# A change to a kernel

A Trainium2 kernel in raw Bass. Each change is traced through the code before it is run; then its result is given, and at the end why.

## The inputs

From the reference program:

~~~python
kernel_name = 'mk_macaron_d1_jaxref_r4_5ff95c'
~~~

The reference program's inputs, by name, type and shape:

~~~text
L0_attn_x: float32 [4, 2048, 256]
L0_attn_W_q: float32 [256, 256]
L0_attn_W_k: float32 [256, 256]
L0_attn_W_v: float32 [256, 256]
L0_attn_W_g: float32 [256, 256]
L0_attn_W_o: float32 [256, 256]
L0_attn_log_decay: float32 [256]
L0_ffn_norm_g: float32 [256]
L0_ffn_norm_b: float32 [256]
L0_ffn_slot_g: float32 [256]
L0_ffn_slot_b: float32 [256]
L0_ffn_scale: float32 [1]
L0_ffn_slot_embeds: float32 [16, 64, 256]
L0_ffn_Wg: float32 [16, 256, 512]
L0_ffn_bg: float32 [16, 512]
L0_ffn_Wu: float32 [16, 256, 512]
L0_ffn_bu: float32 [16, 512]
L0_ffn_Wd: float32 [16, 512, 256]
L0_ffn_bd: float32 [16, 256]
~~~

## The kernel

This version passes the check below. Parts that the changes do not touch are left out, as marked.

~~~python
import math
from collections import namedtuple
from contextlib import ExitStack
import concourse.bass as bass
from concourse import mybir
F32 = mybir.dt.float32
F32R = mybir.dt.float32r
ALU = mybir.AluOpType
ACT = mybir.ActivationFunctionType
AX_X = mybir.AxisListType.X
P = 128
B, T, D = 4, 2048, 256
E, S, F = 16, 64, 512
CHUNK = 32
EPS = 1e-5
KD = D // P
KF = F // P
SL = E * S
NSC = SL // P
GT = 4
GN = GT * P
NG = T // GN
BANK = 512
HB = SL // BANK
DMA = 16
AT_SLOTS = 34624
AT_ROW_MAX = AT_SLOTS + 4 * KD * SL * B
AT_LOGITS = AT_ROW_MAX + 4 * B * NG * GT
AT_EXP = AT_LOGITS + 4 * NG * NSC * GN
AT_PARTS = AT_EXP + 4 * NSC * GN + 28672
AT_SMALL = AT_PARTS + 32768
LOGITS_GROUP = 4 * NSC * GN
class Scope:
# ... lines 34 to 36 left out
    def sb(self, name, shape, dt=F32):
        return self.ctx.enter_context(self.nc.sbuf_tensor(self.tag + name, shape, dt))
    def ps(self, name, shape):
        return self.ctx.enter_context(self.nc.psum_tensor(self.tag + name, shape, F32))
    def sem(self, name):
        self.named[name] = self.nc.alloc_semaphore(self.tag + name)
        self.sems.append(self.named[name])
        return self.named[name]
# ... lines 45 to 48 left out
class Stage:
    def __init__(self, al, tag):
        self.al, self.tag, self.named = al, tag, {}
    def sb(self, name, shape, offset, dt=F32):
        return self.al.nc.alloc_sbuf_tensor_at(self.al.tag + self.tag + name, shape, dt, offset=offset)
    def row(self, offset, *tensors):
        made = []
        for name, shape, dt in tensors:
            made.append(self.sb(name, shape, offset, dt))
            offset += -(-4 * math.prod(shape[1:]) // 32) * 32
        return made
    def sem(self, name):
        self.named[name] = self.al.sem(self.tag + name)
        return self.named[name]
    def __getitem__(self, name):
        return self.named[name]
def rd(ap):
    return ap.bitcast(F32)
def dve_wait(dve, c, sem, value):
    dve.wait_ge(sem, value)
    dve.memset(c["dve_carrier"][:, :], 0.0)
def pool_wait(pool, c, sem, value, col=0):
    pool.wait_ge(sem, value)
    pool.tensor_tensor(c["pool_carrier"][:, col:col + 1], c["minus_half"][:, 0:1], c["minus_half"][:, 0:1], ALU.add)
def token_places(al, tag):
    st = Stage(al, tag)
    place = AT_EXP + 4 * NSC * GN
    xin = st.row(place, *((f"xin{i}", [P, GT, D], F32) for i in range(2)))
    xT_hi = st.row(place + 12288, *((f"xT_hi{i}", [P, KD, GN], F32R) for i in range(2)))
    xT_lo = st.row(place + 20480, *((f"xT_lo{i}", [P, KD, GN], F32R) for i in range(2)))
    stats0, stats1, mv0, mv1, var_eps0, var_eps1, rstd0, rstd1 = st.row(
        AT_SMALL, ("stats0", [P, GT, 6], F32), ("stats1", [P, GT, 6], F32), ("mv0", [P, GT, 2], F32), ("mv1", [P, GT, 2], F32),
        ("var_eps0", [P, GT], F32), ("var_eps1", [P, GT], F32), ("rstd0", [P, GT], F32), ("rstd1", [P, GT], F32))
    return Tokens(xin, xT_hi, xT_lo, (stats0, stats1), (mv0, mv1), (var_eps0, var_eps1), (rstd0, rstd1))
def first_tokens(al, c, tag, tk, x_in, banks):
    x_g = x_in.rearrange("b (g p t) d -> (b g) p t d", g=NG, t=GT)
    loaded = [al.sem(f"{tag}loaded{i}") for i in range(2)]
    stats_done, mv_done, var_done, rstd_done, xn_done, tr_done, hi_done, lo_done = (
        al.sem(tag + n) for n in ("stats_done", "mv_done", "var_done", "rstd_done", "xn_done", "tr_done", "hi_done", "lo_done"))
    def load(sp, i):
        sp.dma_start(tk.xin[i][:, :, :], x_g[i]).then_inc(loaded[i], DMA)
    def all_loaded(sp):
        for s in loaded:
            sp.wait_ge(s, DMA)
    def statistics(dve):
        dve.wait_ge(loaded[0], DMA)
        for t in range(GT):
            dve.bn_stats(tk.stats[0][:, t, :], tk.xin[0][:, t, :]).then_inc(stats_done, 1)
        dve_wait(dve, c, stats_done, GT)
        for t in range(GT):
            dve.bn_aggr(tk.mv[0][:, t, :], tk.stats[0][:, t, :]).then_inc(mv_done, 1)
    def scale(pool):
        pool_wait(pool, c, mv_done, GT)
        pool.tensor_scalar(tk.var_eps[0][:, :], tk.mv[0][:, :, 1], 1.0 + EPS, EPS * EPS, ALU.mult, ALU.add).then_inc(var_done, 1)
        pool.wait_ge(var_done, 1)
        pool.tensor_tensor(tk.rstd[0][:, :], tk.var_eps[0][:, :], c["minus_half"][:, 0:GT], ALU.pow).then_inc(rstd_done, 1)
    def normalize(dve):
        dve.wait_ge(rstd_done, 1)
        dve.wait_ge(mv_done, GT)
        for t in range(GT):
            dve.tensor_scalar(tk.xin[0][:, t, :], tk.xin[0][:, t, :], tk.mv[0][:, t, 0:1], tk.rstd[0][:, t:t + 1],
                              ALU.subtract, ALU.mult).then_inc(xn_done, 1)
    def transpose(pe):
        pe.wait_ge(xn_done, GT)
        for k in range(KD):
            for t in range(GT):
                mm = pe.transpose(banks[k][:, t * P:(t + 1) * P], tk.xin[0][:, t, k * P:(k + 1) * P], c["ident"][:, :])
            mm.then_inc(tr_done, 1)
# ... lines 117 to 126 left out
        al = Scope(nc, ctx, "su_")
        emb, scale = al.sb("emb", [P, NSC, D]), al.sb("scale", [P, 1])
        columns, both = al.sb("columns", [P, 2, KD]), al.sb("both", [P, 2, KD])
        gains, offsets, scaled_gain = al.sb("gains", [P, KD]), al.sb("offsets", [P, KD]), al.sb("scaled_gain", [P, KD])
        shift_all = al.sb("shift_all", [P, 1])
        plain, weights = al.sb("plain", [P, KD, SL]), al.sb("weights", [P, KD, SL])
        bias_rows = al.sb("bias_rows", [E * KF, 2, P])
        stats, mv = al.sb("stats", [P, NSC, 6]), al.sb("mv", [P, NSC, 2])
        var_eps, rstd = al.sb("var_eps", [P, NSC]), al.sb("rstd", [P, NSC])
        banks = [al.ps(f"bank{i}", [P, BANK]) for i in range(8)]
# ... lines 137 to 141 left out
        stats_done, mv_done, var_done, rstd_done = (al.sem(n) for n in ("stats_done", "mv_done", "var_done", "rstd_done"))
        emb_done, shift_mm, all_out, shift_done = (al.sem(n) for n in ("emb_done", "shift_mm", "all_out", "shift_done"))
        tr_done, plain_done, weights_done, hi_done, lo_done = (
            al.sem(n) for n in ("tr_done", "plain_done", "weights_done", "hi_done", "lo_done"))
# ... lines 146 to 149 left out
        block = ctx.enter_context(nc.Block())
# ... lines 151 to 181 left out
            pool.tensor_tensor(rstd[:, :], var_eps[:, :], c["minus_half"][:, 0:NSC], ALU.pow).then_inc(rstd_done, 1)
# ... lines 183 to 268 left out
    xin, xT_hi, xT_lo, stats, mv, var_eps, rstd = tk
# ... lines 270 to 281 left out
    xT = al.sb("xT", [P, KD, GN], AT_SMALL + 2048)
    ps_l, ps_t, ps_s = banks[0:2], banks[2:4], banks[4:8]
    x_loaded = [al.sem(f"x_loaded{i}") for i in range(2)]
# ... lines 285 to 287 left out
    stats_done, mv_done, var_done, rstd_done = (al.sem(n) for n in ("stats_done", "mv_done", "var_done", "rstd_done"))
    xn_by_act, minus_done, offset_done = al.sem("xn_by_act"), al.sem("minus_done"), al.sem("offset_done")
    xn_done, chunk_max, row_tr, row_max_done = (al.sem(n) for n in ("xn_done", "chunk_max", "row_tr", "row_max_done"))
    scaled, slots_done, last_slots_done = al.sem("scaled"), al.sem("slots_done"), al.sem("last_slots_done")
    xT_tr, xT_hi_done = al.sem("xT_tr"), al.sem("xT_hi_done")
# ... lines 293 to 298 left out
    LAST = B * NG - 1
# ... lines 300 to 333 left out
        x_g = x_in.rearrange("b (g p t) d -> (b g) p t d", g=NG, t=GT)
# ... lines 335 to 387 left out
        def norm_scale(i, par):
            pool_wait(pool, c, mv_done, GT * (i + 1))
            pool.tensor_scalar(var_eps[par][:, :], mv[par][:, :, 1], 1.0 + EPS, EPS * EPS,
                               ALU.mult, ALU.add).then_inc(var_done, 1)
            pool.wait_ge(var_done, i + 1)
            pool.tensor_tensor(rstd[par][:, :], var_eps[par][:, :], c["minus_half"][:, 0:GT],
                               ALU.pow).then_inc(rstd_done, 1)
# ... lines 395 to 452 left out
        for s, count in ((lo_by_dve, KD), (stats_done, GT), (mv_done, GT), (xn_done, 1), (tsum_done, 1), (e_lo_done, 1), (scaled, 3)):
            dve.sem_inc(s, count)
        def token_stats(i, par):
            if not (isinstance(i, int) and i < 2):
                dve.wait_ge(x_loaded[par], DMA * (i // 2))
            for t in range(GT):
                dve.bn_stats(stats[par][:, t, :], xin[par][:, t, :]).then_inc(stats_done, 1)
            dve_wait(dve, c, stats_done, GT * (i + 1))
            for t in range(GT):
                dve.bn_aggr(mv[par][:, t, :], stats[par][:, t, :]).then_inc(mv_done, 1)
# ... lines 463 to 499 left out
        def normalize(i):
            dve.wait_ge(rstd_done, i + 1)
            dve.wait_ge(mv_done, GT * (i + 1))
            for t in range(GT):
                last = dve.tensor_scalar(xin[i][:, t, :], xin[i][:, t, :], mv[i][:, t, 0:1],
                                         rstd[i][:, t:t + 1], ALU.subtract, ALU.mult)
            last.then_inc(xn_done, 1)
# ... lines 507 to 605 left out
        def normalize(b, g, par, tiles=range(GT)):
# ... lines 607 to 634 left out
                def tokens_hi(*parts):
                    if fill and exists(b, g, 1):
                        for k in parts or range(KD):
                            transposed_hi(i + 1, (g + 1) % 2, k, pool_makes_lo(b, g))
# ... lines 639 to 721 left out
        def transpose_tokens(i, par, b, g):
            wait_normalized(pe, i, b, g)
            for k in range(KD):
                for t in range(GT):
                    mm = pe.transpose(ps_t[k][:, t * P:(t + 1) * P], xin[par][:, t, k * P:(k + 1) * P],
                                      c["ident"][:, :])
                mm.then_inc(xT_tr, 1)
# ... lines 729 to 745 left out
        def transpose_exp(j, g, t, fill, halves=range(HB)):
# ... lines 747 to 863 left out
def expert_stage(nc, c, al, banks, route, combine, prm, slots, eout, neg_row_max, max_rows_dram):
# ... lines 865 to 871 left out
    raw = {n: (raw0[i], raw1[i]) for i, n in enumerate("gud")}
# ... lines 873 to 881 left out
    max_parts, max_rows = al.row(AT_PARTS + 30720, ("max_parts", [P, 2, B * NG * GT], F32R), ("max_rows", [P, P], F32))
    ps_h, ps_o, ps_m = banks[0:4], banks[4:6], banks[6]
    max_hi_done, max_lo_done, max_tr, max_out, max_stored = (
        al.sem(n) for n in ("max_hi_done", "max_lo_done", "max_tr", "max_out", "max_stored"))
# ... lines 886 to 988 left out
        def weights_hi(e, pair, q):
            act.wait_ge(gate_up_loaded[q], 2 * DMA * (pair + 1))
            act.wait_ge(hidden_mm, KF * (e - 1))
            for n in "gu":
                act.activation(hi[n][q][:, :, :], raw[n][q][:, :, :], ACT.Copy).then_inc(gate_up_hi, 1)
            slots_hi(act, e, q)
# ... lines 995 to 1061 left out
    def pe_program(pe):
# ... lines 1063 to 1104 left out
            emit(pair, False)
        emit(E // 2 - 1, True)
# ... lines 1107 to 1113 stand in the diff
    BY_POOL = (0, 2, 4, 6)
    BY_DVE = tuple(sc for sc in range(NSC) if sc not in BY_POOL)
# ... lines 1116 to 1125 left out
    xin0, xin1, xout0, xout1 = al.row(AT_LOGITS + 2 * LOGITS_GROUP, *((n, [P, GT, D], F32) for n in ("xin0", "xin1", "xout0", "xout1")))
    xin, xout = (xin0, xin1), (xout0, xout1)
    eo = al.sb("eo", [P, 2, NSC, W], AT_SLOTS, F32R)
    max_rows = [al.sb("max_rows0", [P, GN], first_place + 16384, F32R), al.sb("max_rows1", [P, GN], AT_EXP + 16384, F32R)]
    ones = al.sb("ones", [P, P], first_place + 18432, F32R)
    half_inv = [al.sb(f"half_inv{t}", [P, 1], first_place + 18944 + 32 * t) for t in range(GT)]
    ps_y, ps_e, ps_r = banks[0:4], (banks[7], banks[4]), (banks[6], banks[5])
# ... lines 1133 to 1139 stand in the diff
    (ones_done, max_mm, shifted, exp_done, hi_done, lo_by_dve, lo_by_pool,
     inv_done, chunk_used, mixed, finished, twos_done, eo_hi_first, eo_hi_done, eo_first,
     eo_lo_done, half_read) = (al.sem(n) for n in names)
    LAST = B * NG - 1
# ... lines 1144 to 1147 left out
        emit(B - 1)
    def exists(b, g, ahead):
# ... lines 1150 to 1155 stand in the diff
    def load_max_rows(sp, n, par):
        sp.dma_start(rd(max_rows[par][0:2, :]), max_rows_dram[:, n, :]).then_inc(rows_loaded[par], DMA)
# ... lines 1158 to 1170 left out
        for sc in range(begin, end):
# ... lines 1172 to 1181 left out
    def sp_program(sp):
        x_g = x_in.rearrange("b (g p t) d -> (b g) p t d", g=NG, t=GT)
# ... lines 1184 to 1198 left out
        def emit(b):
            for g in range(NG):
                i = b * NG + g
                if known(b, g) >= 1:
# ... lines 1203 to 1208 stand in the diff
                    for h in range(2):
                        sp.wait_ge(lo_by_pool, len(BY_POOL) * i + (h + 1) * len(BY_POOL) // 2)
                        sp.sem_inc(half_read, 1)
                        sp.wait_ge(exp_done, NSC * i + (h + 1) * NSC // 2)
# ... lines 1213 to 1220 stand in the diff
            pool.tensor_tensor(e_lo[:, sc, :], lt[par][:, sc, :], rd(e_hi[:, sc, :]),
                               ALU.subtract).then_inc(lo_by_pool, 1)
        def first_slot_out(sc):
            pool_wait(pool, c, experts["eout_done"], 1 + 2 * B * (sc + 1))
# ... lines 1225 to 1234 left out
        for sc in range(NSC - 1):
            first_slot_out(sc)
        pool.wait_ge(experts["hidden_mm"], KF * (E - 1))
        def emit(b):
            for g in range(NG):
                i = b * NG + g
                for m, sc in enumerate(BY_POOL):
                    lo_part(i, g % 2, sc)
                    if known(b, g) == 0 and m == 1:
                        first_slot_out(NSC - 1)
# ... lines 1245 to 1250 stand in the diff
            dve.wait_ge(hi_done, NSC * n + sc + 1)
            dve.tensor_tensor(e_lo[:, sc, :], ps_e[BY_DVE.index(sc) % 2][:, :], rd(e_hi[:, sc, :]),
                              ALU.subtract).then_inc(lo_by_dve, 1)
# ... lines 1254 to 1263 left out
        for sc in range(NSC):
# ... lines 1265 to 1268 left out
        def emit(b):
            for g in range(NG):
                i = b * NG + g
                n = known(b, g)
                for sc in range(NSC):
# ... lines 1274 to 1278 left out
                        lo_part(i + nxt, (g + nxt) % 2, (sc + LO_AHEAD) % NSC)
# ... lines 1280 to 1285 stand in the diff
            act.activation(eo[:, par, sc, 0:D], eout[:, b, sc, :], ACT.Copy).then_inc(eo_hi_done, 1)
        def exponential(n, par, sc, first):
            act.wait_ge(shifted, NSC * n + sc + 1)
# ... lines 1289 to 1310 left out
        def emit(b):
            for g in range(NG):
                i = b * NG + g
                for sc in range(NSC):
# ... lines 1315 to 1318 left out
                    if exists(b, 0, NG) and sc == TAIL - 1:
                        if g == 0 and known(b, g) > 0:
# ... lines 1321 to 1326 stand in the diff
            tile = slice(t * P, (t + 1) * P)
# ... lines 1328 to 1339 left out
        def emit(b):
            for g in range(NG):
# ... lines 1342 to 1345 left out
                for sc in range(TAIL + 1):
# ... lines 1347 to 1357 left out
                        mm.then_inc(chunk_used, 1)
# ... lines 1359 to 1364 stand in the diff
                    for sc in range(TAIL + 1, NSC):
                        if t == 0:
                            pe.wait_ge(hi_done, NSC * i + sc + 1)
# ... lines 1368 to 1370 left out
                    for sc in range(TAIL, NSC):
                        if t == 0:
# ... lines 1373 to 1469 stand in the diff
                 "s_mm", "s_masked", "o_mm", "o_gated", "o_hi_done", "o_lo_done", "y_mm", "y_done")
        (stats_done, mv_done, var_done, rstd_done, xn_done, base_done, xT_tr, xT_hi_done,
         xT_lo_done, xT_out, q_mm, q_out, gate_mm, gate_done, v_mm, v_out,
         s_mm, s_masked, o_mm, o_gated, o_hi_done, o_lo_done, y_mm, y_done) = (al.sem(n) for n in names)
        tokens = first_tokens(al, c, "next_", tk, x_out, ps_q)
        block = ctx.enter_context(nc.Block())
        def groups(eng, emit):
# ... lines 1477 to 1481 left out
            emit(NGR - 2, 0, True, 1)
            emit(NGR - 1, 1, True, 0)
        @block.sync
# ... lines 1485 to 1492 stand in the diff
                    sp.dma_start(xin[q][:, :, :], x_g[g + 2]).then_inc(x_loaded[q], DMA)
                if ahead == 1:
                    for i, s in enumerate(stored):
# ... lines 1496 to 1505 left out
        def _(pool):
            def norm_scale(g, q):
                pool_wait(pool, c, mv_done, GT * (g + 1))
                pool.tensor_scalar(var_eps[:, :], mv[q][:, :, 1], 1.0, EPS, ALU.mult, ALU.add).then_inc(var_done, 1)
                pool.wait_ge(var_done, g + 1)
                pool.tensor_tensor(rstd[q][:, :], var_eps[:, :], c["minus_half"][:, 0:GT], ALU.pow).then_inc(rstd_done, 1)
            def residual(g, q, first):
                pool.wait_ge(xn_done, g + 1)
# ... lines 1514 to 1520 stand in the diff
                    norm_scale(g + 1, 1 - q)
                    residual(g + 1, 1 - q, not before)
            groups(pool, emit)
            tokens.scale(pool)
# ... lines 1525 to 1531 stand in the diff
                for t in range(GT):
                    dve.bn_aggr(mv[q][:, t, :], stats[:, t, :]).then_inc(mv_done, 1)
            def normalize(g, q, first):
                dve.wait_ge(rstd_done, g + 1)
# ... lines 1536 to 1546 left out
            def tokens_lo(g, q):
                for k in range(KD):
                    minus_hi(xT_lo[q][:, k, :], xT[q][:, k, :], xT_hi[q][:, k, :], xT_hi_done, KD * g + k + 1, xT_lo_done)
# ... lines 1550 to 1561 left out
            def finish(g, q, first):
                dve.wait_ge(base_done, g + 1)
                if not first:
                    dve.wait_ge(stored[q], 1 + DMA * (g // 2))
                for h in range(KD):
# ... lines 1567 to 1577 stand in the diff
                if ahead >= 1:
                    normalize(g + 1, 1 - q, not before)
                if ahead == 0:
                    tokens.statistics(dve)
# ... lines 1582 to 1598 left out
        def _(act):
            def tokens_hi(g, q):
                for k in range(KD):
                    act.wait_ge(xT_tr, KD * g + k + 1)
                    act.activation(xT[q][:, k, :], ps_t[k][:, :], ACT.Copy).then_inc(xT_out, 1)
                for k in range(KD):
                    act.wait_ge(xT_out, KD * g + k + 1)
                    act.activation(xT_hi[q][:, k, :], xT[q][:, k, :], ACT.Copy).then_inc(xT_hi_done, 1)
            def gated_hi(g):
# ... lines 1608 to 1614 stand in the diff
                    act.activation(qT[:, k, :], ps_q[k][:, :], ACT.Copy).then_inc(q_out, 1)
                if before:
# ... lines 1617 to 1630 left out
        def _(pe):
# ... lines 1632 to 1635 left out
            def transpose_tokens(g, q):
                pe.wait_ge(xn_done, g + 1)
                for k in range(KD):
                    for t in range(GT):
                        mm = pe.transpose(ps_t[k][:, t * P:(t + 1) * P], xn[q][:, t, k * P:(k + 1) * P], c["ident"][:, :])
                    mm.then_inc(xT_tr, 1)
# ... lines 1642 to 1656 left out
            def mix_values(g):
                pe.wait_ge(s_masked, g + 1)
                pe.wait_ge(v_out, KD * (g + 1))
                for k in range(KD):
                    cols = slice(k * P, (k + 1) * P)
# ... lines 1662 to 1672 stand in the diff
                project(ps_g, "g", q, gate_mm)
                if ahead >= 1:
                    if before:
                        if not (isinstance(g, int) and g == 1):
# ... lines 1677 to 1690 left out
                for t in range(GT):
                    cols = slice(t * P, (t + 1) * P)
# ... lines 1693 to 1698 left out
            mix_values(NGR - 1)
            pe.wait_ge(o_lo_done, KD * NGR)
            pe.wait_ge(y_done, KD * (NGR - 1))
# ... lines 1702 to 1710 stand in the diff
        route, experts, combine = Stage(al, "r_"), Stage(al, "e_"), Stage(al, "c_")
# ... lines 1712 to 1719 stand in the diff
                                 scratch["normalized"], scratch["inverse"])
        block = ctx.enter_context(nc.Block())
        @block.sync
        def _(sp):
            r_programs[0](sp)
            e_programs[0](sp)
            c_programs[0](sp)
        @block.gpsimd
        def _(pool):
            r_programs[1](pool)
            e_programs[1](pool)
            c_programs[1](pool)
        @block.vector
        def _(dve):
            r_programs[2](dve)
            e_programs[2](dve)
            c_programs[2](dve)
        @block.scalar
        def _(act):
            r_programs[3](act)
            e_programs[3](act)
            c_programs[3](act)
        @block.tensor
        def _(pe):
            r_programs[4](pe)
            e_programs[4](pe)
            c_programs[4](pe)
def macaron_kernel(nc, prm, out):
    with ExitStack() as ctx:
        al = Scope(nc, ctx, "")
        c = {n: al.sb(n, [P, w]) for n, w in (("ident", P), ("ones", P), ("minus_half", 8), ("dve_carrier", 1), ("pool_carrier", 2),
                                              ("gain", KD), ("shift", KD), ("slot_shift", NSC),
                                              ("biases", 2 * E * KF))}
        c["emb_hi"], c["emb_lo"] = al.sb("emb_hi", [P, KD, SL], F32R), al.sb("emb_lo", [P, KD, SL], F32R)
        scratch = {"logits": nc.dram_tensor("logits", (B * NG, P, NSC, GN), F32, kind="Internal").ap(),
                   "max_rows": nc.dram_tensor("max_rows", (2, B * NG, GN), F32, kind="Internal").ap(),
                   "inverse": nc.dram_tensor("inverse", (SL,), F32, kind="Internal").ap(),
                   "normalized": nc.dram_tensor("normalized", (B * NG, P, GT, D), F32, kind="Internal").ap()}
# ... lines 1758 to 1768 stand in the diff
        "slot_embeds": "L0_ffn_slot_embeds", "Wg": "L0_ffn_Wg", "bg": "L0_ffn_bg", "Wu": "L0_ffn_Wu",
        "bu": "L0_ffn_bu", "Wd": "L0_ffn_Wd", "bd": "L0_ffn_bd"}
def kernel(**inputs):
# ... lines 1772 to 1776 left out
    arrays, prm = {}, {}
    for short, name in _INS.items():
        a = _np.ascontiguousarray(inputs[name])
        arrays[f"in_{name}"] = a
        prm[short] = nc.dram_tensor(f"in_{name}", a.shape, _mybir.dt.from_np(a.dtype), kind="ExternalInput").ap()
# ... lines 1782 to 1785 left out
~~~

## The check

Each version is built for the chip and then run in the instruction-level simulator with its race detector on. The run must end, and the outputs must be finite and agree with the reference within bounds. A version can fail by a data race, a semaphore race, a deadlock, NaN or inf, wrong values, a read of memory that it has not written, or a refusal by the build. The simulator fills memory that was never written with NaN and refuses most reads of bytes that still belong to an earlier tile.

## Change 1, to the kernel above

~~~diff
--- before.py
+++ after.py
@@ -1107,7 +1107,7 @@
         down(E - 1, 1, False)
     return FirstExpert(load_first, first_gate_up, first_up_lo, first_down, first_in_hi, first_in_lo, second_gate_up, second_gate_lo), \
         (sp_program, pool_program, dve_program, act_program, pe_program)
-def combine_stage(nc, c, al, banks, experts, x_in, x_out, logits_dram, max_rows_dram, eout):
+def combine_stage(nc, c, al, banks, experts, x_in, x_out, logits_dram, max_rows_dram, eout, stored, following):
     NT = T // P
     W = 2 * D + 2
     LO = D + 2
@@ -1133,7 +1133,10 @@
     lt_loaded = [[al.sem(f"lt_loaded{i}{h}") for h in range(2)] for i in range(2)]
     rows_loaded = [al.sem(f"rows_loaded{i}") for i in range(2)]
     x_loaded = [al.sem(f"x_loaded{i}") for i in range(2)]
-    stored = [al.sem(f"stored{i}") for i in range(2)]
+    last_store_waits = stored is None
+    if last_store_waits:
+        stored = [al.sem(f"stored{i}") for i in range(2)]
+    att = following(banks[5:7]) if following else None
     names = ("ones_done", "max_mm", "shifted", "exp_done", "hi_done", "lo_by_dve", "lo_by_pool",
              "inv_done", "chunk_used", "mixed", "finished", "twos_done", "eo_hi_first", "eo_hi_done", "eo_first",
              "eo_lo_done", "half_read")
@@ -1150,6 +1153,8 @@
         return not isinstance(b, int) or b * NG + g + ahead <= LAST
     def known(b, g):
         return b * NG + g if isinstance(b, int) else B * NG
+    def ahead_of(b):
+        return att is not None and isinstance(b, int) and b == B - 1
     def load_logits(sp, n, par, h):
         half = slice(h * NSC // 2, (h + 1) * NSC // 2)
         sp.dma_start(lt[par][:, half, :], logits_dram[n][:, half, :]).then_inc(lt_loaded[par][h], DMA)
@@ -1203,6 +1208,9 @@
                     store(i - 1, (g + 1) % 2)
                     if exists(b, g, 1):
                         load_x(i + 1, (g + 1) % 2)
+                if ahead_of(b) and g == 0:
+                    sp.wait_ge(eo_lo_done, NSC * (B - 1))
+                    att.load(sp)
                 if exists(b, g, 2):
                     sp.wait_ge(max_mm, i + 1)
                     load_max_rows(sp, i + 2, g % 2)
@@ -1213,8 +1221,11 @@
                         load_logits(sp, i + 2, g % 2, h)
         batches(sp, emit)
         store(LAST, 1)
-        for s in stored:
-            sp.wait_ge(s, B * NG // 2 * DMA)
+        if att is not None:
+            att.all_loaded(sp)
+        if last_store_waits:
+            for s in stored:
+                sp.wait_ge(s, B * NG // 2 * DMA)
     def pool_program(pool):
         def lo_part(n, par, sc):
             pool.wait_ge(hi_done, NSC * n + sc + 1)
@@ -1245,6 +1256,15 @@
                     if exists(b, 0, NG) and m == 1:
                         for k in range(NSC // NG):
                             slot_out_lo(b + 1, (b + 1) % 2, NSC // NG * g + k)
+                    if ahead_of(b) and g == 2 and m == 1:
+                        att.scale(pool)
+                    if ahead_of(b) and g == 2 and m == 2:
+                        att.normalize(pool, 0, 2)
+                if ahead_of(b) and g == 0:
+                    att.steps(pool)
+                if ahead_of(b) and g == 2:
+                    att.normalize(pool, 2, GT)
+                    att.mask(pool)
         batches(pool, emit)
     def dve_program(dve):
         def lo_part(n, par, sc):
@@ -1280,6 +1300,19 @@
                     if sc >= NSC - 2:
                         for t in range(1) if sc == NSC - 2 else range(1, GT):
                             finish(i, g % 2, t, n < 2)
+                            if ahead_of(b) and g == NG - 1 and t < KD:
+                                att.tokens_lo(dve, t)
+                    if ahead_of(b):
+                        if g == 1 and sc == 2:
+                            att.decay(dve, 0)
+                        if g == 1 and sc == 4:
+                            att.statistics(dve, 0, 2)
+                        if g == 2 and sc == 2:
+                            att.statistics(dve, 2, GT)
+                            att.decay(dve, 1)
+                        if g == NG - 1:
+                            for part in {0: (0, 1), 2: (2,), 3: (3,)}.get(sc, ()):
+                                att.weights_lo(dve, part)
         batches(dve, emit)
     def act_program(act):
         def slot_out_hi(b, par, sc):
@@ -1321,6 +1354,16 @@
                             act.wait_ge(mixed, NT * b)
                         for k in range(NSC // NG):
                             slot_out_hi(b + 1, (b + 1) % 2, NSC // NG * g + k)
+                    if ahead_of(b):
+                        if g == 1 and sc == NSC - 1:
+                            att.decay_log(act)
+                        if g == 2 and sc == NSC - 1:
+                            att.decay_powers(act)
+                        if g == NG - 1 and 3 <= sc < 7:
+                            att.weights_hi(act, sc - 3)
+                if ahead_of(b) and g == NG - 1:
+                    for k in range(KD):
+                        att.tokens_hi(act, k)
         batches(act, emit)
     def pe_program(pe):
         def by_hi(n, bpar, t, sc):
@@ -1359,6 +1402,10 @@
                     if sc == 1 and known(b, g) == 0:
                         pe.wait_ge(experts["eout_done"], 1 + B * E)
                         spread_max(pe, 1, 1, True)
+                    if ahead_of(b) and g == NG - 1 and sc < 4:
+                        if sc == 0:
+                            pe.wait_ge(shifted, NSC * (LAST + 1))
+                        att.weights(pe, sc)
                 if exists(b, g, 2):
                     spread_max(pe, i + 2, g % 2, False)
                 for t in range(GT):
@@ -1373,97 +1420,156 @@
                             lo_ready(i, sc)
                         mm = by_lo(i, bpar, t, sc)
                     mm.then_inc(mixed, 1)
+                    if ahead_of(b) and g == NG - 1 and t < KD:
+                        att.transpose(pe, t)
         batches(pe, emit)
     return FirstGroup(load_first, make_ones, first_shifts, first_spread), \
         (sp_program, pool_program, dve_program, act_program, pe_program)
-def attention_stage(nc, c, tag, prm, x_in, x_out, stored, tk):
+def attention_places(al, tag):
+    st = Stage(al, tag)
+    after_outputs = AT_SLOTS + 2 * 4 * GT * D
+    free = AT_EXP + 40960
+    xout = st.row(AT_SLOTS, *((f"xout{i}", [P, GT, D], F32) for i in range(2)))
+    base0, base1, xT_hi1, xT_lo1, xT1, qT, v, gate0, sc = st.row(
+        after_outputs, ("base0", [P, GT, D], F32), ("base1", [P, GT, D], F32), ("xT_hi1", [P, KD, GN], F32R),
+        ("xT_lo1", [P, KD, GN], F32R), ("xT1", [P, KD, GN], F32), ("qT", [P, KD, GN], F32), ("v", [P, GT, D], F32),
+        ("gate0", [P, KD, GN], F32), ("sc", [P, GT, P], F32))
+    raw = st.row(AT_LOGITS, *((f"raw_{n}", [P, KD, D], F32) for n in "qkvgo"))
+    xin1, xT_lo0, gate1, o, o_hi, o_lo, xn1 = st.row(
+        AT_LOGITS + 10240, ("xin1", [P, GT, D], F32), ("xT_lo0", [P, KD, GN], F32R), ("gate1", [P, KD, GN], F32),
+        ("o", [P, KD, GN], F32), ("o_hi", [P, KD, GN], F32R), ("o_lo", [P, KD, GN], F32R), ("xn1", [P, GT, D], F32))
+    w_hi = st.row(free, *((f"hi_{n}", [P, KD, D], F32R) for n in "mvgo"))
+    w_lo = st.row(free + 8192, *((f"lo_{n}", [P, KD, D], F32R) for n in "mvgo"))
+    mask, steps, ld, zcol, xin0, xn0, xT0, xT_hi0, stats, mv0, mv1, var_eps, rstd0, rstd1 = st.row(
+        free + 16384, ("mask", [P, P], F32), ("steps", [P, P], F32), ("ld", [P, 1], F32), ("zcol", [P, 6], F32),
+        ("xin0", [P, GT, D], F32), ("xn0", [P, GT, D], F32), ("xT0", [P, KD, GN], F32), ("xT_hi0", [P, KD, GN], F32R),
+        ("stats", [P, GT, 6], F32), ("mv0", [P, GT, 2], F32), ("mv1", [P, GT, 2], F32), ("var_eps", [P, GT], F32),
+        ("rstd0", [P, GT], F32), ("rstd1", [P, GT], F32))
+    return Attention(dict(zip("qkvgo", raw)), dict(zip("mvgo", w_hi)), dict(zip("mvgo", w_lo)), ld, zcol, steps, mask,
+                     (xin0, xin1), (xn0, xn1), (base0, base1), xout, (xT_hi0, xT_hi1), (xT_lo0, xT_lo1), (xT0, xT1), qT, v,
+                     (gate0, gate1), sc, o, o_hi, o_lo, stats, (mv0, mv1), var_eps, (rstd0, rstd1))
+def attention_ahead(al, c, prm, x_in, x_stored, pl, banks):
+    x_g = x_in.rearrange("b (g t p) d -> (b g) p t d", g=NG, t=GT)
+    w_loaded, ld_loaded = al.sem("n_w_loaded"), al.sem("n_ld_loaded")
+    x_loaded = [al.sem(f"n_x_loaded{i}") for i in range(2)]
+    names = ("w_tr", "w_hi_done", "w_lo_done", "z_step", "a_step", "steps_done", "mask_done", "stats_done", "mv_done",
+             "var_done", "rstd_done", "xn_done", "xT_tr", "xT_out", "xT_hi_done", "xT_lo_done")
+    (w_tr, w_hi_done, w_lo_done, z_step, a_step, steps_done, mask_done, stats_done, mv_done,
+     var_done, rstd_done, xn_done, xT_tr, xT_out, xT_hi_done, xT_lo_done) = (al.sem("n_" + n) for n in names)
+    jobs = [(n, k) for n in "mvgo" for k in range(KD)]
+    raw, ld, zcol, steps, mask = pl.raw, pl.ld, pl.zcol, pl.steps, pl.mask
+    def load(sp):
+        for i, s in enumerate(x_stored):
+            sp.wait_ge(s, DMA)
+            sp.dma_start(pl.xin[i][:, :, :], x_g[i]).then_inc(x_loaded[i], DMA)
+        sp.dma_start(ld[:, :], prm["log_decay"][0:1].rearrange("(a n) -> a n", a=1).to_broadcast([P, 1])).then_inc(ld_loaded, DMA)
+        for n in "qkvgo":
+            sp.dma_start(raw[n][:, :, :], prm["W_" + n].rearrange("(k p) d -> p k d", p=P)).then_inc(w_loaded, DMA)
+    def all_loaded(sp):
+        sp.wait_ge(x_loaded[1], DMA)
+    def steps_of_tokens(pool):
+        pool.iota(steps[:, :], [[1, P]], base=0, channel_multiplier=-1, allow_small_or_imprecise_dtypes=True).then_inc(steps_done, 1)
+    def decay(dve, part):
+        if part == 0:
+            dve.wait_ge(ld_loaded, DMA)
+            dve.tensor_scalar(zcol[:, 0:1], ld[:, :], -1.0, 0.0, ALU.mult, ALU.max).then_inc(z_step, 1)
+            dve.wait_ge(z_step, 1)
+            dve.scalar_tensor_tensor(out=zcol[:, 1:2], in0=zcol[:, 0:1], scalar=2.0, in1=ld[:, :],
+                                     op0=ALU.mult, op1=ALU.add).then_inc(z_step, 1)
+            dve.wait_ge(steps_done, 1)
+            dve.tensor_scalar(steps[:, :], steps[:, :], 0.0, None, ALU.max).then_inc(z_step, 1)
+        else:
+            dve.wait_ge(a_step, 2)
+            dve.tensor_tensor(zcol[:, 5:6], zcol[:, 0:1], zcol[:, 3:4], ALU.add).then_inc(z_step, 1)
+            dve.wait_ge(z_step, 4)
+            dve.tensor_scalar(zcol[:, 4:5], zcol[:, 5:6], -1.0, None, ALU.mult).then_inc(z_step, 1)
+    def decay_log(act):
+        act.wait_ge(z_step, 2)
+        act.activation(zcol[:, 2:3], zcol[:, 1:2], ACT.Exp, scale=-1.0).then_inc(a_step, 1)
+        act.wait_ge(a_step, 1)
+        act.activation(zcol[:, 3:4], zcol[:, 2:3], ACT.Ln, bias=c["ones"][:, 0:1]).then_inc(a_step, 1)
+    def decay_powers(act):
+        act.wait_ge(z_step, 5)
+        act.activation(mask[:, :], steps[:, :], ACT.Exp, scale=zcol[:, 4:5]).then_inc(a_step, 1)
+    def mask_of_chunks(pool):
+        pool.wait_ge(a_step, 3)
+        blocks = mask[:, :].rearrange("p (c i) -> p c i", i=CHUNK)
+        pool.affine_select(out=mask[:, :], in_=mask[:, :], compare_op=ALU.is_ge, fill=0.0, base=0,
+                           pattern=[[1, P]], channel_multiplier=-1).then_inc(mask_done, 1)
+        pool.wait_ge(mask_done, 1)
+        pool.affine_select(out=blocks, in_=blocks, compare_op=ALU.is_ge, fill=0.0, base=0,
+                           pattern=[[-CHUNK, P // CHUNK], [0, CHUNK]], channel_multiplier=1).then_inc(mask_done, 1)
+    def statistics(dve, begin, end):
+        if begin == 0:
+            dve.wait_ge(x_loaded[0], DMA)
+        for t in range(begin, end):
+            dve.bn_stats(pl.stats[:, t, :], pl.xin[0][:, t, :]).then_inc(stats_done, 1)
+        if end == GT:
+            dve_wait(dve, c, stats_done, GT)
+            for t in range(GT):
+                dve.bn_aggr(pl.mv[0][:, t, :], pl.stats[:, t, :]).then_inc(mv_done, 1)
+    def scale(pool):
+        pool_wait(pool, c, mv_done, GT)
+        pool.tensor_scalar(pl.var_eps[:, :], pl.mv[0][:, :, 1], 1.0, EPS, ALU.mult, ALU.add).then_inc(var_done, 1)
+        pool.wait_ge(var_done, 1)
+        pool.tensor_tensor(pl.rstd[0][:, :], pl.var_eps[:, :], c["minus_half"][:, 0:GT], ALU.pow).then_inc(rstd_done, 1)
+    def normalize(pool, begin, end):
+        if begin == 0:
+            pool_wait(pool, c, rstd_done, 1, 1)
+        for t in range(begin, end):
+            pool.tensor_scalar(pl.xn[0][:, t, :], pl.xin[0][:, t, :], pl.mv[0][:, t, 0:1], pl.rstd[0][:, t:t + 1],
+                               ALU.subtract, ALU.mult).then_inc(xn_done, 1)
+    def weights(pe, n):
+        if n == 0:
+            pe.wait_ge(w_loaded, 5 * DMA)
+        if n >= 2:
+            pe.wait_ge(w_lo_done, 2 * (n - 1))
+        for m in range(2):
+            w, k = jobs[2 * n + m]
+            cols = slice(k * P, (k + 1) * P)
+            for j in range(KD):
+                if w == "m":
+                    mm = pe.matmul(banks[n % 2][:, m * D:(m + 1) * D], raw["q"][:, j, cols], raw["k"][:, j, :],
+                                   start=j == 0, stop=j == KD - 1)
+                else:
+                    mm = pe.transpose(banks[n % 2][:, m * D + j * P:m * D + (j + 1) * P], raw[w][:, j, cols], c["ident"][:, :])
+        mm.then_inc(w_tr, 1)
+    def weights_hi(act, n):
+        act.wait_ge(w_tr, n + 1)
+        for m in range(2):
+            w, k = jobs[2 * n + m]
+            act.activation(pl.w_hi[w][:, k, :], banks[n % 2][:, m * D:(m + 1) * D], ACT.Copy).then_inc(w_hi_done, 1)
+    def weights_lo(dve, n):
+        for m in range(2):
+            w, k = jobs[2 * n + m]
+            dve.wait_ge(w_hi_done, 2 * n + m + 1)
+            dve.tensor_tensor(pl.w_lo[w][:, k, :], banks[n % 2][:, m * D:(m + 1) * D], rd(pl.w_hi[w][:, k, :]),
+                              ALU.subtract).then_inc(w_lo_done, 1)
+    def transpose(pe, k):
+        pe.wait_ge(xn_done, GT)
+        pe.wait_ge(w_lo_done, 6 + 2 * k)
+        for t in range(GT):
+            mm = pe.transpose(banks[k][:, t * P:(t + 1) * P], pl.xn[0][:, t, k * P:(k + 1) * P], c["ident"][:, :])
+        mm.then_inc(xT_tr, 1)
+    def tokens_hi(act, k):
+        act.wait_ge(xT_tr, k + 1)
+        act.activation(pl.xT[0][:, k, :], banks[k][:, :], ACT.Copy).then_inc(xT_out, 1)
+        act.wait_ge(xT_out, k + 1)
+        act.activation(pl.xT_hi[0][:, k, :], pl.xT[0][:, k, :], ACT.Copy).then_inc(xT_hi_done, 1)
+    def tokens_lo(dve, k):
+        dve.wait_ge(xT_hi_done, k + 1)
+        dve.tensor_tensor(pl.xT_lo[0][:, k, :], pl.xT[0][:, k, :], rd(pl.xT_hi[0][:, k, :]), ALU.subtract).then_inc(xT_lo_done, 1)
+    return AttentionAhead(load, all_loaded, steps_of_tokens, decay, decay_log, decay_powers, mask_of_chunks, statistics, scale,
+                          normalize, weights, weights_hi, weights_lo, transpose, tokens_hi, tokens_lo)
+def attention_stage(nc, c, tag, pl, x_in, x_stored, x_out, stored, tk):
     NGR = B * NG
     with ExitStack() as ctx:
         al = Scope(nc, ctx, tag)
-        xout = [al.sb(f"xout{i}", [P, GT, D]) for i in range(2)]
-        w_hi = {n: al.sb(f"hi_{n}", [P, KD, D], F32R) for n in "mvgo"}
-        w_lo = {n: al.sb(f"lo_{n}", [P, KD, D], F32R) for n in "mvgo"}
-        ld, zcol = al.sb("ld", [P, 1]), al.sb("zcol", [P, 6])
-        steps, mask = al.sb("steps", [P, P]), al.sb("mask", [P, P])
-        xin = [al.sb(f"xin{i}", [P, GT, D]) for i in range(2)]
-        xn = [al.sb(f"xn{i}", [P, GT, D]) for i in range(2)]
-        base = [al.sb(f"base{i}", [P, GT, D]) for i in range(2)]
-        xT_hi = [al.sb(f"xT_hi{i}", [P, KD, GN], F32R) for i in range(2)]
-        xT_lo = [al.sb(f"xT_lo{i}", [P, KD, GN], F32R) for i in range(2)]
-        xT = [al.sb(f"xT{i}", [P, KD, GN]) for i in range(2)]
-        qT, v = al.sb("qT", [P, KD, GN]), al.sb("v", [P, GT, D])
-        gate = [al.sb(f"gate{i}", [P, KD, GN]) for i in range(2)]
-        sc = al.sb("sc", [P, GT, P])
-        o, o_hi, o_lo = al.sb("o", [P, KD, GN]), al.sb("o_hi", [P, KD, GN], F32R), al.sb("o_lo", [P, KD, GN], F32R)
-        stats, mv = al.sb("stats", [P, GT, 6]), [al.sb(f"mv{i}", [P, GT, 2]) for i in range(2)]
-        var_eps, rstd = al.sb("var_eps", [P, GT]), [al.sb(f"rstd{i}", [P, GT]) for i in range(2)]
+        w_hi, w_lo, mask, xin, xn, base, xout = pl.w_hi, pl.w_lo, pl.mask, pl.xin, pl.xn, pl.base, pl.xout
+        xT_hi, xT_lo, xT, qT, v, gate, sc = pl.xT_hi, pl.xT_lo, pl.xT, pl.qT, pl.v, pl.gate, pl.sc
+        o, o_hi, o_lo, stats, mv, var_eps, rstd = pl.o, pl.o_hi, pl.o_lo, pl.stats, pl.mv, pl.var_eps, pl.rstd
         ps = [al.ps(f"ps{i}", [P, BANK]) for i in range(8)]
         ps_t, ps_q, ps_v, ps_g = ps[0:2], ps[2:4], ps[4:6], ps[6:8]
-        def weights_block():
-            with ExitStack() as wctx:
-                wa = Scope(nc, wctx, tag + "w_")
-                w_raw = {n: wa.sb(f"raw_{n}", [P, KD, D]) for n in "qkvgo"}
-                loaded, w_tr, hi_done, lo_done = (wa.sem(n) for n in ("loaded", "w_tr", "hi_done", "lo_done"))
-                z_step, a_step, steps_done, mask_done = (wa.sem(n) for n in ("z_step", "a_step", "steps_done", "mask_done"))
-                block = wctx.enter_context(nc.Block())
-                jobs = [(n, k) for n in "mvgo" for k in range(KD)]
-                @block.sync
-                def _(sp):
-                    for n in "qkvgo":
-                        sp.dma_start(w_raw[n][:, :, :], prm["W_" + n].rearrange("(k p) d -> p k d", p=P)).then_inc(loaded, DMA)
-                    sp.dma_start(ld[:, :], prm["log_decay"][0:1].rearrange("(a n) -> a n", a=1).to_broadcast([P, 1]))                      .then_inc(loaded, DMA)
-                    sp.wait_ge(loaded, 6 * DMA)
-                @block.gpsimd
-                def _(pool):
-                    pool.iota(steps[:, :], [[1, P]], base=0, channel_multiplier=-1,
-                              allow_small_or_imprecise_dtypes=True).then_inc(steps_done, 1)
-                    pool.wait_ge(a_step, 3)
-                    blocks = mask[:, :].rearrange("p (c i) -> p c i", i=CHUNK)
-                    pool.affine_select(out=mask[:, :], in_=mask[:, :], compare_op=ALU.is_ge, fill=0.0, base=0,
-                                       pattern=[[1, P]], channel_multiplier=-1).then_inc(mask_done, 1)
-                    pool.wait_ge(mask_done, 1)
-                    pool.affine_select(out=blocks, in_=blocks, compare_op=ALU.is_ge, fill=0.0, base=0,
-                                       pattern=[[-CHUNK, P // CHUNK], [0, CHUNK]], channel_multiplier=1).then_inc(mask_done, 1)
-                @block.scalar
-                def _(act):
-                    act.wait_ge(z_step, 2)
-                    act.activation(zcol[:, 2:3], zcol[:, 1:2], ACT.Exp, scale=-1.0).then_inc(a_step, 1)
-                    act.wait_ge(a_step, 1)
-                    act.activation(zcol[:, 3:4], zcol[:, 2:3], ACT.Ln, bias=c["ones"][:, 0:1]).then_inc(a_step, 1)
-                    act.wait_ge(z_step, 5)
-                    act.activation(mask[:, :], steps[:, :], ACT.Exp, scale=zcol[:, 4:5]).then_inc(a_step, 1)
-                    for n, (w, k) in enumerate(jobs):
-                        act.wait_ge(w_tr, n + 1)
-                        act.activation(w_hi[w][:, k, :], ps[n][:, 0:D], ACT.Copy).then_inc(hi_done, 1)
-                @block.vector
-                def _(dve):
-                    dve.wait_ge(loaded, 6 * DMA)
-                    dve.tensor_scalar(zcol[:, 0:1], ld[:, :], -1.0, 0.0, ALU.mult, ALU.max).then_inc(z_step, 1)
-                    dve.wait_ge(z_step, 1)
-                    dve.scalar_tensor_tensor(out=zcol[:, 1:2], in0=zcol[:, 0:1], scalar=2.0, in1=ld[:, :],
-                                             op0=ALU.mult, op1=ALU.add).then_inc(z_step, 1)
-                    dve.wait_ge(a_step, 2)
-                    dve.tensor_tensor(zcol[:, 5:6], zcol[:, 0:1], zcol[:, 3:4], ALU.add).then_inc(z_step, 1)
-                    dve.wait_ge(z_step, 3)
-                    dve.tensor_scalar(zcol[:, 4:5], zcol[:, 5:6], -1.0, None, ALU.mult).then_inc(z_step, 1)
-                    dve.wait_ge(steps_done, 1)
-                    dve.tensor_scalar(steps[:, :], steps[:, :], 0.0, None, ALU.max).then_inc(z_step, 1)
-                    for n, (w, k) in enumerate(jobs):
-                        dve.wait_ge(hi_done, n + 1)
-                        dve.tensor_tensor(w_lo[w][:, k, :], ps[n][:, 0:D], rd(w_hi[w][:, k, :]), ALU.subtract).then_inc(lo_done, 1)
-                @block.tensor
-                def _(pe):
-                    pe.wait_ge(loaded, 6 * DMA)
-                    for n, (w, k) in enumerate(jobs):
-                        cols = slice(k * P, (k + 1) * P)
-                        for j in range(KD):
-                            if w == "m":
-                                mm = pe.matmul(ps[n][:, 0:D], w_raw["q"][:, j, cols], w_raw["k"][:, j, :],
-                                               start=j == 0, stop=j == KD - 1)
-                            else:
-                                mm = pe.transpose(ps[n][:, j * P:(j + 1) * P], w_raw[w][:, j, cols], c["ident"][:, :])
-                        mm.then_inc(w_tr, 1)
-        weights_block()
         x_loaded = [al.sem(f"x_loaded{i}") for i in range(2)]
         names = ("stats_done", "mv_done", "var_done", "rstd_done", "xn_done", "base_done", "xT_tr", "xT_hi_done",
                  "xT_lo_done", "xT_out", "q_mm", "q_out", "gate_mm", "gate_done", "v_mm", "v_out",
@@ -1485,8 +1591,8 @@
         def _(sp):
             x_g = x_in.rearrange("b (g t p) d -> (b g) p t d", g=NG, t=GT)
             y_g = x_out.rearrange("b (g t p) d -> (b g) p t d", g=NG, t=GT)
-            for n in range(2):
-                sp.dma_start(xin[n][:, :, :], x_g[n]).then_inc(x_loaded[n], DMA)
+            for s in x_stored:
+                sp.wait_ge(s, NGR // 2 * DMA)
             def emit(g, q, before, ahead):
                 if ahead == 2:
                     sp.wait_ge(base_done, g + 1)
@@ -1514,7 +1620,8 @@
                 if not first:
                     pool.wait_ge(y_done, KD * (g - 1))
                 pool.tensor_tensor(base[q][:, :, :], xin[q][:, :, :], xn[q][:, :, :], ALU.add).then_inc(base_done, 1)
-            norm_scale(0, 0)
+            for s in (var_done, rstd_done):
+                pool.sem_inc(s, 1)
             residual(0, 0, True)
             def emit(g, q, before, ahead):
                 if ahead >= 1:
@@ -1525,7 +1632,8 @@
         @block.vector
         def _(dve):
             def token_stats(g, q):
-                dve.wait_ge(x_loaded[q], DMA * (g // 2 + 1))
+                if not (isinstance(g, int) and g == 1):
+                    dve.wait_ge(x_loaded[q], DMA * (g // 2))
                 for t in range(GT):
                     dve.bn_stats(stats[:, t, :], xin[q][:, t, :]).then_inc(stats_done, 1)
                 dve_wait(dve, c, stats_done, GT * (g + 1))
@@ -1567,11 +1675,8 @@
                     dve.wait_ge(y_mm, KD * g + h + 1)
                     dve.tensor_tensor(xout[q][:, 2 * h:2 * h + 2, :], ps_t[h][:, :].rearrange("p (t d) -> p t d", d=D),
                                       base[q][:, 2 * h:2 * h + 2, :], ALU.add).then_inc(y_done, 1)
-            for s in stored:
-                dve.sem_inc(s, 1)
-            token_stats(0, 0)
-            normalize(0, 0, True)
-            tokens_lo(0, 0)
+            for s, count in ((xn_done, 1), (xT_lo_done, KD), (stats_done, GT), (mv_done, GT), (stored[0], 1), (stored[1], 1)):
+                dve.sem_inc(s, count)
             def emit(g, q, before, ahead):
                 if ahead >= 1:
                     token_stats(g + 1, 1 - q)
@@ -1608,7 +1713,8 @@
                 for k in range(KD):
                     act.wait_ge(o_gated, KD * g + k + 1)
                     act.activation(o_hi[:, k, :], o[:, k, :], ACT.Copy).then_inc(o_hi_done, 1)
-            tokens_hi(0, 0)
+            for s in (xT_out, xT_hi_done):
+                act.sem_inc(s, KD)
             def emit(g, q, before, ahead):
                 for k in range(KD):
                     act.wait_ge(q_mm, KD * g + k + 1)
@@ -1662,11 +1768,13 @@
                     for t in range(GT):
                         mm = pe.matmul(ps_v[k][:, t * P:(t + 1) * P], v[:, t, cols], sc[:, t, :], start=True, stop=True)
                     mm.then_inc(o_mm, 1)
-            transpose_tokens(0, 0)
             def emit(g, q, before, ahead):
-                pe.wait_ge(xT_lo_done, KD * (g + 1))
-                pe.wait_ge(q_out, KD * g)
+                if before:
+                    pe.wait_ge(xT_lo_done, KD * (g + 1))
+                    pe.wait_ge(q_out, KD * g)
                 project(ps_q, "m", q, q_mm)
+                if not before:
+                    pe.sem_inc(xT_tr, KD)
                 if before:
                     mix_values(g - 1)
                     pe.wait_ge(s_masked, g)
@@ -1702,9 +1810,13 @@
             rows(ps_t, o_hi, o_lo, "o", y_mm)
 FirstExpert = namedtuple("FirstExpert", "load_first first_gate_up first_up_lo first_down first_in_hi first_in_lo second_gate_up second_gate_lo")
 FirstGroup = namedtuple("FirstGroup", "load_first make_ones first_shifts first_spread")
+Attention = namedtuple("Attention", "raw w_hi w_lo ld zcol steps mask xin xn base xout xT_hi xT_lo xT qT v gate sc o o_hi o_lo "
+                                    "stats mv var_eps rstd")
+AttentionAhead = namedtuple("AttentionAhead", "load all_loaded steps decay decay_log decay_powers mask statistics scale normalize "
+                                              "weights weights_hi weights_lo transpose tokens_hi tokens_lo")
 Tokens = namedtuple("Tokens", "xin xT_hi xT_lo stats mv var_eps rstd")
 FirstTokens = namedtuple("FirstTokens", "load all_loaded statistics scale normalize transpose hi lo")
-def feed_forward(nc, c, tag, prm, tk, x_in, x_stored, x_out, scratch):
+def feed_forward(nc, c, tag, prm, tk, x_in, x_stored, x_out, stored, scratch, attention=None):
     with ExitStack() as ctx:
         al = Scope(nc, ctx, tag)
         banks = [al.ps(f"bank{i}", [P, BANK]) for i in range(8)]
@@ -1712,8 +1824,9 @@
         slots = route.sb("slots", [P, KD, E, B, S], AT_SLOTS)
         neg_row_max = route.sb("neg_row_max", [P, B, NG, GT], AT_ROW_MAX)
         eout = experts.sb("eout", [P, B, NSC, D], AT_LOGITS)
+        following = (lambda two: attention_ahead(al, c, prm, x_out, stored, attention, two)) if attention else None
         first_group, c_programs = combine_stage(nc, c, combine, banks, experts, x_in, x_out, scratch["logits"],
-                                                scratch["max_rows"], eout)
+                                                scratch["max_rows"], eout, stored, following)
         first_expert, e_programs = expert_stage(nc, c, experts, banks, route, first_group, prm, slots, eout, neg_row_max,
                                                 scratch["max_rows"])
         r_programs = route_stage(c, route, tk, banks, first_expert, x_in, x_stored, slots, neg_row_max, scratch["logits"],
@@ -1758,11 +1871,12 @@
         x_a = nc.dram_tensor("x_after_ffn", (B, T, D), F32, kind="Internal").ap()
         x_b = nc.dram_tensor("x_after_attention", (B, T, D), F32, kind="Internal").ap()
         first, second = token_places(al, "t1_"), token_places(al, "t2_")
-        b_stored = [al.sem(f"b_stored{i}") for i in range(2)]
+        attention = attention_places(al, "at_")
+        a_stored, b_stored = ([al.sem(f"{n}_stored{i}") for i in range(2)] for n in "ab")
         setup_stage(nc, c, prm, first)
-        feed_forward(nc, c, "f1", prm, first, prm["x"], (), x_a, scratch)
-        attention_stage(nc, c, "at_", prm, x_a, x_b, b_stored, second)
-        feed_forward(nc, c, "f2", prm, second, x_b, [(s, 1 + B * NG // 2 * DMA) for s in b_stored], out, scratch)
+        feed_forward(nc, c, "f1", prm, first, prm["x"], (), x_a, a_stored, scratch, attention)
+        attention_stage(nc, c, "at_", attention, x_a, a_stored, x_b, b_stored, second)
+        feed_forward(nc, c, "f2", prm, second, x_b, [(s, 1 + B * NG // 2 * DMA) for s in b_stored], out, None, scratch)
 _INS = {"x": "L0_attn_x", "W_q": "L0_attn_W_q", "W_k": "L0_attn_W_k", "W_v": "L0_attn_W_v", "W_g": "L0_attn_W_g",
         "W_o": "L0_attn_W_o", "log_decay": "L0_attn_log_decay", "norm_g": "L0_ffn_norm_g", "norm_b": "L0_ffn_norm_b",
         "slot_g": "L0_ffn_slot_g", "slot_b": "L0_ffn_slot_b", "scale": "L0_ffn_scale",
~~~

### Trace

1. The hunks in order.
   - `combine_stage` takes `stored` and `following`, and `att` gets `banks[5:7]`.
   - SP gains `att.load` at b=3, g=0 and makes the last store waits conditional.
   - Pool gains steps, scale, normalize and mask. DVE gains decay, statistics, `weights_lo` and `tokens_lo`. ACT gains the decay functions, `weights_hi` and `tokens_hi`. PE gains `weights` and `transpose`.
   - `attention_places` fixes SBUF offsets, and `attention_ahead` holds the moved code.
   - `attention_stage` loses `weights_block` and its group 0 prologue, and gains `sem_inc` seeds.
   - `feed_forward` and `macaron_kernel` pass the new arguments.

2. Addresses. AT_SLOTS is 34624, AT_LOGITS 67648, AT_EXP 133184, AT_PARTS 178240 and AT_SMALL 211008.
   - `xout` takes 34624..42816, and the row from `base0` to `sc` takes 42816..77632.
   - `raw` takes 67648..77888, and `xin1` to `xn1` take 77888..106560.
   - `free` is 174144: `w_hi` runs to 182336, `w_lo` to 190528, and the last row to 208256, below AT_SMALL.
   - The next tokens' `xT_lo[0]` ends at 174144. `xT_lo[1]` shares bytes with `w_hi`, but `first_tokens` uses index 0 only.

3. Do early loads hit live combine data? `eo` ends at 67520, below `raw`. `eout` batches 0 and 1 cover 67648..84032, which holds `raw` and `xin1`. SP first runs `sp.wait_ge(eo_lo_done, NSC * (B - 1))`, 24. Whether or not that count includes batch 0, the conversions of batches 0 and 1 are behind it. The combine places for `lt`, `e_hi` and `e_lo` are left out, so their distance from 174144..208256 cannot be checked.

4. Does the load of x groups 0 and 1 read finished DRAM? `sp.wait_ge(s, DMA)` runs at i=12. A later store on one parity needs `xout` rewritten by `finish`, whose own wait line is not printed. Stores to 11 are issued by then. Groups 0 and 1 are far behind, and nothing printed contradicts the order.

5. The last stores may still run when f1's block ends. They read combine's `xout` at 108608..116800. Attention's places end at 106560 and resume at 174144, and the next tokens begin at 149568, so the bytes stay intact. SP then waits `NGR // 2 * DMA`, 128, per semaphore, equal to eight stores each, before loading group 2. The second feed-forward passes None and keeps its waits.

6. Decay counts. DVE part 0 raises `z_step` to 3, and ACT waits for 2 and raises `a_step` to 2. Part 1 waits for that, makes 4, waits 4, makes 5. ACT waits 5 and makes `a_step` 3, and Pool's mask waits 3. `steps` is written by the iota after g=0 and clamped behind `steps_done`. Each reader has its writer.

7. Statistics and normalize. Four `bn_stats` give 4, `dve_wait` takes 4, and `mv_done` becomes 4. Pool's scale and then `pool_wait(pool, c, rstd_done, 1, 1)` order the same-engine reads through SBUF. `xn_done` ends at 4, which the PE transpose awaits. ld, weights and `xin[1]` are awaited by DVE, by PE (80) and by `all_loaded`.

8. Can DVE's early `weights_lo` deadlock? At g=3, sc=0 it handles parts 0 and 1, needing PE `weights(1)` at sc=1 and ACT `weights_hi(1)` at sc=4. Those ACT steps need exponentials up to chunk 5. Chunk 3 shares its `ps_e` bank with chunk 7 of group 14. DVE runs `lo_part` LO_AHEAD chunks ahead, so that appears behind it. Parts 2 and 3 need ACT sc=5 and 6. Chunk 5 needs chunk 1's low part, which precedes DVE sc=0. No cycle shows in the printed lines; the value of LO_AHEAD is left out.

9. Bank handover to PE. Group 15 spreads into `ps_r[1]`, bank 5, and group 14 into bank 6. `pe.wait_ge(shifted, NSC * (LAST + 1))`, 128, covers both. `weights(2)` reuses bank 5 after `w_lo_done` 2 and `weights(3)` reuses bank 6 after 4. The transposes wait for 6 and 8. PE never writes a bank with a pending reader.

10. Do the two readers share a bank in time? The removed code gave every job its own bank, `ps[n][:, 0:D]`. Now jobs 2n and 2n+1 share `banks[n % 2]`. For n=0, ACT reads columns 0:256 of bank 5 and makes `w_hi_done` 1. It then issues, with no further wait, a read of columns 256:512 of bank 5. DVE, parked on `dve.wait_ge(w_hi_done, 2 * n + m + 1)`, value 1, starts its own read of columns 0:256 of bank 5. Nothing orders that read against ACT's second read, and both cover all 128 partitions.

11. The Trainium skill's PSUM page says two different engines on one bank and quadrant collide even when both read and the columns are disjoint. The readers then mostly get wrong data. Here w_hi job 1 and w_lo job 0 are exposed, and the same pair recurs for n=1, 2 and 3. No wait closes it: ACT's second read has only `w_tr` before it, and DVE's first read needs only the first count. The open point is whether the detector treats read against read as a conflict.

12. Token transposes. Each k uses one bank. ACT copies it to `xT[0]`, and both later reads come from SBUF, so DVE's `tokens_lo` touches no PSUM.

13. Attention seeds. `xn_done` 1, `stats_done` 4, `mv_done` 4, `xT_lo_done` 2, `var_done` and `rstd_done` 1, `xT_out` and `xT_hi_done` 2, `xT_tr` 2.
   - Group 1 then waits `mv_done` 8, `var_done` 2, `xn_done` 2, `xT_tr` 3 and 4, `xT_hi_done` 3 and 4, `xT_lo_done` 4, and each is reached.
   - Group 2's x wait is `DMA * (2 // 2)`, 16, the first new load. Group 14 waits 112, its seventh.
   - PE's g=0 projection has no wait, but its operands were written before the block began.

14. Weighing. Counts, lifetimes and PE bank reuse hold in the printed lines. The remaining fault is step 10: ACT and DVE reading bank 5, then bank 6, together, which the release at the first half makes nearly certain. It would be met first as a PSUM bank conflict in f1's last combine group. The doubt is whether the check reports two reads; if it does not, the version probably passes, subject to the unseen combine places.

Verdict before the run: it fails with a data race (chance of passing: 52 in 100).

### Result

The version failed with a data race.

~~~text
PsumBankConflict: PSUM bank conflict (core 0): DVE READ(f1bank5) and the earlier Activation READ(f1bank5) both use PSUM bank 5, partitions 0-31, and nothing orders them: the earlier instruction is Activation instruction #909 and engine DVE is only synchronized with Activation instructions through #908.
Prior Instruction I-6145 : ACT Activation out=[dt.float32r@at_hi_m_100_set+256:[[512, 128], [1, 256]]] in=[dt.float32@f1bank5_set+256:[[512, 128], [1, 256]], 0, 1, 0] func=ActivationFunctionType.Copy  update:S[f1n_w_hi_done]++1
Current Instruction I-3996 : DVE TensorTensor wait:S[f1n_w_hi_done]>=1 out=[dt.float32r@at_lo_m_104_set:[[512, 128], [1, 256]]] in=[dt.float32@f1bank5_set:[[512, 128], [1, 256]], dt.float32@at_hi_m_100_set:[[512, 128], [1, 256]]] op=AluOpType.subtract  update:S[f1n_w_lo_done]++1
~~~

## Trying a fix

Step 10 found it: DVE's bank 5 read waits `w_hi_done` >= 1, while ACT's #909, reading columns from 256, is that semaphore's second increment; DVE is synchronized only through #908. A repair must hold DVE's first half until both ACT reads of `banks[n % 2]` are counted, for every n.

~~~diff
--- before.py
+++ after.py
@@ -1543,5 +1543,5 @@
         for m in range(2):
             w, k = jobs[2 * n + m]
-            dve.wait_ge(w_hi_done, 2 * n + m + 1)
+            dve.wait_ge(w_hi_done, 2 * (n + 1))
             dve.tensor_tensor(pl.w_lo[w][:, k, :], banks[n % 2][:, m * D:(m + 1) * D], rd(pl.w_hi[w][:, k, :]),
                               ALU.subtract).then_inc(w_lo_done, 1)
~~~

Both low halves now wait for 2, 4, 6 and 8, so each ACT read pair precedes DVE's reads. ACT returns to that bank only behind `w_tr`, which PE raises after `w_lo_done` covers the pair. DVE's second half already needed these counts, so no new deadlock arises and the totals stay. The remaining doubt is a hidden second fault: left-out combine places or the seeded attention counts. Chance of passing: 83 in 100.

The patched version passed the check.

The run confirms that no printed or hidden fault stops the patched version in the simulator; it was not run on a chip. The patch cures the fault in all four parts, giving up only the overlap of DVE's first subtraction with ACT's second copy. The forecast's "ACT returns to that bank only behind `w_tr`" is false: `tokens_hi` returns behind `xT_tr`, which PE raises after `w_lo_done` 6 or 8. Its "A repair must hold DVE's first half" is too strict: ordering ACT's second read of the bank after DVE's first read would also separate the two.

## Why change 1 failed

The deciding rule is in the message and the Trainium skill's PSUM page: accesses by different engines need ordering per bank and quadrant, reads against reads and disjoint columns included. The removed `weights_block` had the same one-step wait, but each job had its own bank, `ps[n][:, 0:D]`, which kept the two readers apart. By that page a chip is harmed when the reads overlap in time: `PSUM_COLLISION` and mostly wrong data for the readers.

The trace in hindsight. The verdict, a data race, was right, though its stated 52 in 100 chance of passing leaned slightly the other way. Step 10 decided it, and step 11 supplied the rule. The result settles the doubt in steps 11 and 14: the detector does report two reads. Steps 3, 4 and 8 rested partly on left-out lines: the `lt`, `e_hi` and `e_lo` places, the wait in `finish`, and LO_AHEAD. The patched version keeps the lines they discuss apart from the DVE wait, so on those points it shows no simulator fault. The runs named no second fault.

To carry over. When results that had a PSUM bank each are packed two to a bank, check every wait that releases a second engine after the first half: it must cover all of the first engine's accesses to that bank and quadrant, reads of other columns included, or those it does not cover must be ordered after the second engine's accesses.
